# ScalarE program of the expert phase: staging of the per-block expert weights split in two and rescheduled within the block loop

A Trainium2 kernel in raw Bass, reviewed for correctness before it was run.

## The reference

~~~python
import numpy as np
import jax
import jax.numpy as jnp
def _softmax(x, axis=-1):
    return jax.nn.softmax(x, axis=axis)
def _gelu(x):
    return jax.nn.gelu(x, approximate=True)
def _silu(x):
    return jax.nn.silu(x)
def _sigmoid(x):
    return jax.nn.sigmoid(x)
def _layernorm(x, axis=-1, eps=1e-05):
    m = jnp.mean(x, axis=axis, keepdims=True)
    v = jnp.var(x, axis=axis, keepdims=True)
    return (x - m) / jnp.sqrt(v + eps)
def _scatter_add(tgt, idx, src, axis=0):
    return tgt.at[idx].add(src)
def _segment_sum(src, seg, n):
    return jax.ops.segment_sum(src, seg, n)
kernel_name = 'mk_adaln_d1_jaxref_r8_2d99ca'
def setup_inputs(seed: int=0):
    np.random.seed(seed)
    _w = jnp.asarray
    def _L0_attn_setup():
        import jax, jax.numpy as jnp
        import numpy as np
        B, S, D = (2, 256, 128)
        H = 16
        DK = 128
        DV = 128
        EPS = 1e-05
        key = jax.random.key(seed)
        k1, k2, k3, k4 = jax.random.split(key, 4)
        x = jax.random.normal(k1, (B, S, D), dtype=jnp.float32)
        Wq = jax.random.normal(k2, (DK, D), dtype=jnp.float32) * 0.02
        Wk = jax.random.normal(k3, (DK, D), dtype=jnp.float32) * 0.02
        Wv = jax.random.normal(k4, (DV, D), dtype=jnp.float32) * 0.02
        return {'x': x, 'Wq': Wq, 'Wk': Wk, 'Wv': Wv}
    _L0_attn_in = _L0_attn_setup()
    def _L0_ffn_setup():
        import jax, jax.numpy as jnp
        import numpy as np
        B, S, D, H, E, K = (2, 256, 128, 256, 8, 2)
        key = jax.random.key(seed)
        ks = jax.random.split(key, 8)
        s_in = 1.0 / np.sqrt(D)
        s_hid = 1.0 / np.sqrt(H)
        return {'x': jax.random.normal(ks[0], (B, S, D), dtype=jnp.float32), 'w1': jax.random.normal(ks[1], (E, D, H), dtype=jnp.float32) * s_in, 'b1': jax.random.normal(ks[2], (E, H), dtype=jnp.float32) * 0.01, 'w2': jax.random.normal(ks[3], (E, D, H), dtype=jnp.float32) * s_in, 'b2': jax.random.normal(ks[4], (E, H), dtype=jnp.float32) * 0.01, 'w3': jax.random.normal(ks[5], (E, H, D), dtype=jnp.float32) * s_hid, 'b3': jax.random.normal(ks[6], (E, D), dtype=jnp.float32) * 0.01, 'gate_w': jax.random.normal(ks[7], (D, E), dtype=jnp.float32) * s_in}
    _L0_ffn_in = _L0_ffn_setup()
    _L0_c = _w((lambda *s: np.random.randn(*s).astype(np.float32) * 0.05)(16, 128))
    _L0_wmod = _w((lambda *s: np.random.randn(*s).astype(np.float32) * 0.05)(128, 6 * 128) * 128 ** (-0.5))
    _d = {'L0_attn_x': _L0_attn_in['x'], 'L0_attn_Wq': _L0_attn_in['Wq'], 'L0_attn_Wk': _L0_attn_in['Wk'], 'L0_attn_Wv': _L0_attn_in['Wv'], 'L0_ffn_w1': _L0_ffn_in['w1'], 'L0_ffn_b1': _L0_ffn_in['b1'], 'L0_ffn_w2': _L0_ffn_in['w2'], 'L0_ffn_b2': _L0_ffn_in['b2'], 'L0_ffn_w3': _L0_ffn_in['w3'], 'L0_ffn_b3': _L0_ffn_in['b3'], 'L0_ffn_gate_w': _L0_ffn_in['gate_w'], 'L0_c': _L0_c, 'L0_wmod': _L0_wmod}
    _x0 = _d['L0_attn_x']
    _d['L0_attn_x'] = jax.random.normal(jax.random.fold_in(jax.random.key(seed), 1), (16, 512, 128), dtype=_x0.dtype)
    del _x0
    return _d
def reference(L0_attn_x, L0_attn_Wq, L0_attn_Wk, L0_attn_Wv, L0_ffn_w1, L0_ffn_b1, L0_ffn_w2, L0_ffn_b2, L0_ffn_w3, L0_ffn_b3, L0_ffn_gate_w, L0_c, L0_wmod):
    def _L0_attn_ref(x, Wq, Wk, Wv):
        import jax, jax.numpy as jnp
        import numpy as np
        B, S, D = (2, 256, 128)
        H = 16
        DK = 128
        DV = 128
        EPS = 1e-05
        b, s, d = x.shape
        dkh = DK // H
        dvh = DV // H
        Q = (x @ Wq.T).reshape(H, b, s, dkh)
        K = (x @ Wk.T).reshape(H, b, s, dkh)
        V = (x @ Wv.T).reshape(H, b, s, dvh)
        scores = jnp.einsum('hbqd,hbkd->hbqk', Q, K)
        atten = jax.nn.softmax(scores, axis=-1)
        out = jnp.einsum('hbqk,hbkd->hbqd', atten, V).reshape(b, s, -1)
        y = out + x
        mu = jnp.mean(y, axis=(1, 2), keepdims=True)
        var = jnp.var(y, axis=(1, 2), keepdims=True)
        return (y - mu) / jnp.sqrt(var + EPS)
    def _L0_ffn_ref(x, w1, b1, w2, b2, w3, b3, gate_w):
        import jax, jax.numpy as jnp
        import numpy as np
        B, S, D, H, E, K = (2, 256, 128, 256, 8, 2)
        logits = jnp.einsum('bsd,de->bse', x, gate_w)
        top_vals, top_idx = jax.lax.top_k(logits, K)
        gate_scores = jax.nn.softmax(top_vals, axis=-1)
        onehot = jax.nn.one_hot(top_idx, E, dtype=x.dtype)
        w_dense = jnp.einsum('bsk,bske->bse', gate_scores, onehot)
        h = jax.nn.silu(jnp.einsum('bsd,edh->ebsh', x, w1) + b1[:, None, None, :]) * (jnp.einsum('bsd,edh->ebsh', x, w2) + b2[:, None, None, :])
        expert_out = jnp.einsum('ebsh,ehd->ebsd', h, w3) + b3[:, None, None, :]
        return jnp.einsum('ebsd,bse->bsd', expert_out, w_dense)
    x = L0_attn_x
    mod = (_silu(L0_c) @ L0_wmod).reshape(L0_c.shape[0], 6, 1, -1)
    sa, ca, ga, sb, cb, gb = (mod[:, 0], mod[:, 1], mod[:, 2], mod[:, 3], mod[:, 4], mod[:, 5])
    ga = (2 * (ga >= 0) - 1) * jnp.maximum(jnp.abs(ga), 0.25)
    gb = (2 * (gb >= 0) - 1) * jnp.maximum(jnp.abs(gb), 0.25)
    h = _layernorm(x, axis=-1) * (1 + ca) + sa
    x = x + ga * _L0_attn_ref(h, L0_attn_Wq, L0_attn_Wk, L0_attn_Wv)
    h = _layernorm(x, axis=-1) * (1 + cb) + sb
    x = x + gb * _L0_ffn_ref(h, L0_ffn_w1, L0_ffn_b1, L0_ffn_w2, L0_ffn_b2, L0_ffn_w3, L0_ffn_b3, L0_ffn_gate_w)
    return x
_drawn_inputs = setup_inputs
def setup_inputs(seed=0):
    import zlib
    import numpy as np
    out = dict(_drawn_inputs(seed))
    spreads = {}
    factors = {'L0_attn_Wq': 8.0,
     'L0_attn_Wk': 8.0,
     'L0_attn_Wv': 8.0,
     'L0_ffn_b1': 50.381,
     'L0_ffn_b2': 53.035,
     'L0_ffn_b3': 30.673}
    for name, (base, spread) in spreads.items():
        noise = np.random.default_rng([zlib.crc32(name.encode()), seed]).standard_normal(out[name].shape)
        drawn = base * np.exp(spread * noise) if base else spread * noise
        out[name] = jnp.asarray(drawn.astype(out[name].dtype))
    for name, factor in factors.items():
        out[name] = (out[name] * factor).astype(out[name].dtype)
    return out
~~~

## The kernel before

This version passed the check below.

Parts that the change does not touch are left out, as marked.

~~~python
from contextlib import ExitStack
import numpy as np
import concourse.bass as bass
from concourse import mybir
F32 = mybir.dt.float32
BF16 = mybir.dt.bfloat16
F32R = mybir.dt.float32r
U32 = mybir.dt.uint32
I32 = mybir.dt.int32
ALU = mybir.AluOpType
ACT = mybir.ActivationFunctionType
AX_X = mybir.AxisListType.X
P = 128
NB, S, D = 16, 512, 128
HEADS, DK = 16, 8
G = D // DK
TOK = S // HEADS
PARTS = 3
SPREAD = 3
Q_SLOTS = ((0, 0, 0, 2), (1, 0, 1, 2), (2, 0, 0, 1), (2, 1, 0, 1))
K_SLOTS = ((0, 0, 0, 2), (1, 0, 0, 1), (1, 1, 0, 1), (2, 0, 1, 2))
ROWS = 6 * DK
HALF = 64
N8 = HEADS // 2
QUADS = 16
STEPS = 4 * QUADS
LAG = 12
LOADS = 2 * len(Q_SLOTS)
MOVES = 2
PAIR = 2 * TOK
MCOLS = 32
BUFS = 3
TT = S // P
E, HID = 8, 256
HC = HID // P
EPS = 1e-5
BLK = 512
BT = BLK // P
MARKS = (6, 13, NB)
UPTO = [(2 * S * f + E * (BLK - 1)) // BLK for f in MARKS]
FULL = -((E * (BLK - 1) - 2 * S * MARKS[1]) // BLK)
BLOCKS = [FULL, UPTO[2] - FULL]
DONE = [FULL + E, UPTO[1], UPTO[2]]
CAP = NB * S + BLK
SPARE = E * CAP
LEVELS = len(MARKS)
WIDE = D + 2
AT_W, AT_TOKEN = D, D + 1
IDLE_TOKEN = 2 * NB * S
IDLE = 16
IDLE_STEP = 2 * 2 * TT
RING = 7
Y_RING = 4
Y2_RING = 3
FIRST_SUM = 4
LAST_SUMS = MARKS[0]
AT_B1 = HC * D
AT_B2 = AT_B1 + HC
AT_B3 = AT_B2 + HC
W3B = AT_B3 + 1
WCOPY = 4
TWO_ONES = 0x3F803F80
ROOT_GUESS = 0x5F3759DF
ROOT_STEPS = 3
DMA = 16
FRONT = ("x_turn", "q", "k", "v")
def misc_uses(b):
# ... lines 68 to 75 left out
    if b == NB:
        uses = [u for u in uses if u[1] not in ("z_turn", "max_rows") or u[2] == b - 1]
        uses += [(2, "count", 0, 0), (3, "count", 1, 0)]
    return sorted(u for u in uses if 0 <= u[2] < NB)
def misc_table():
    order = [(what, f, 0) for f in range(2) for what in FRONT]
# ... lines 82 to 86 left out
    ]
    return {u: n for n, u in enumerate(order)}
MISC = misc_table()
def misc_index(what, b, g=0):
    return MISC[(what, b, g)]
def mark_of(f):
    return sum(1 for mark in MARKS if f >= mark)
def x_group(b):
    return min(b, 3)
def head(group, h):
    return h % 2, 2 * group + h // 2
def build(nc, x, wqT, wkT, wvT, w1, b1T, w2, b2T, w3, b3, gate_w, cT, wmod, out):
    ctx = ExitStack()
    with ctx:
        def sb(name, shape, dt=F32):
            return ctx.enter_context(nc.sbuf_tensor(name, shape, dt))
        def sem(name):
            return ctx.enter_context(nc.semaphore(name))
        def dram(name, shape, dt=F32):
            return nc.dram_tensor(name, shape, dt, kind="Internal").ap()
# ... lines 107 to 137 left out
        mod_rows = sb("mod_rows", [NB, 3, D])
        bias_sb = sb("bias_sb", [P, 2 * HC + 1, E])
        probs = sb("probs", [P, 8, S])
        x_stats = sb("x_stats", [P, 2, TT, 6])
# ... lines 142 to 211 left out
        block_at_f = sb("block_at_f", [1, max(BLOCKS)])
        block_e = [sb(f"block_e{g}", [1, BLOCKS[g]], I32) for g in range(2)]
        block_at = [sb(f"block_at{g}", [1, BLOCKS[g]], I32) for g in range(2)]
        wmod_row = wmod_sb[0:1].rearrange("p j c -> p (j c)")
# ... lines 216 to 220 left out
        with ExitStack() as attention:
            def pair(i):
                Qt.append(attention.enter_context(nc.sbuf_tensor(f"Qt{i}", [P, N8, S], BF16)))
                Kt.append(attention.enter_context(nc.sbuf_tensor(f"Kt{i}", [P, N8, S], BF16)))
            pair(0)
            Vt = attention.enter_context(nc.sbuf_tensor("Vt", [P, 2, HEADS * 4, 2 * DK], F32))
            v_land = attention.enter_context(nc.sbuf_tensor("v_land", [P, HEADS * 4, DK], F32))
            o_sb = attention.enter_context(nc.sbuf_tensor("o_sb", [P, 2, S], F32))
            x_in = attention.enter_context(nc.sbuf_tensor("x_in", [P, TT, D], F32))
            x_norm = attention.enter_context(nc.sbuf_tensor("x_norm", [P, TT, D], F32))
            hT = attention.enter_context(nc.sbuf_tensor("hT", [P, S], F32))
            v_f = attention.enter_context(nc.sbuf_tensor("v_f", [P, TT, D], F32))
            q_f = attention.enter_context(nc.sbuf_tensor("q_f", [P, S], F32))
            k_f = attention.enter_context(nc.sbuf_tensor("k_f", [P, S], F32))
            q_rest = attention.enter_context(nc.sbuf_tensor("q_rest", [P, S], F32))
            k_rest = attention.enter_context(nc.sbuf_tensor("k_rest", [P, S], F32))
            q_parts = attention.enter_context(nc.sbuf_tensor("q_parts", [P, PARTS, S], BF16))
            k_parts = attention.enter_context(nc.sbuf_tensor("k_parts", [P, PARTS, S], BF16))
# ... lines 239 to 251 left out
        y_rows = [sb(f"y_rows{i}", [P, BT, D]) for i in range(Y_RING)]
        hidden = [probs[:, HC * i:HC * i + HC] for i in range(2)]
        gate_act = [probs[:, 4 + i] for i in range(2)]
        y_sum = probs[:, 6].rearrange("p (t c) -> p t c", t=TT)
        y_gated = probs[:, 7].rearrange("p (t c) -> p t c", t=TT)
        bank = [ctx.enter_context(nc.psum_tensor(f"bank{i}", [P, S], F32)) for i in range(8)]
# ... lines 258 to 391 left out
        def b_is(b, n):
            return isinstance(b, int) and b == n
        def has(b, first, last):
            return not isinstance(b, int) or first <= b <= last
        def later(b, n=1):
            return not isinstance(b, int) or b >= n
        N_CONST = 15
        TABLE = (25, 54)
        IDLE_KNOWN = 30
        N_BLOCKS = sum(BLOCKS)
        def block_at_n(n):
            g = 0 if n < BLOCKS[0] else 1
            return g, n - sum(BLOCKS[:g])
        def sums_at(n):
            b = n - DONE[0] - FIRST_SUM
            return [b] if 0 <= b < LAST_SUMS else []
        def scattered(eng, n):
            eng.wait_ge(s_y_scattered[n % Y_RING], (n // Y_RING + 1) * BT * DMA)
# ... lines 410 to 419 left out
        def set_ones(eng, buf, done):
            for first in (32, HALF + 32):
                eng.memset(Kt[buf][first:first + 32].rearrange("p n q -> p (n q)").bitcast(I32), TWO_ONES)\
                    .then_inc(done, 1)
        @block.sync
        def _(sp):
# ... lines 426 to 539 left out
            def idle_fill(k):
                sp.wait_ge(s_idle_row, k + 2)
                first = SPARE + IDLE_STEP * P * k
                sp.dma_start(rows_dram[first:first + IDLE_STEP * P].rearrange("(p j) c -> p (j c)", p=P),
                             rows[:].rearrange("p f k t c -> p (f k t c)")).then_inc(s_idle_filled, DMA)
            def idle_store():
                sp.wait_ge(s_table, IDLE_KNOWN)
                for e in range(E):
                    at = sp.value_load(idle_at[0:1, e:e + 1], min_val=0, max_val=SPARE)
                    idle = SPARE + e * BLK
                    sp.dma_start(rows_dram[bass.ds(at, BLK)], rows_dram[idle:idle + BLK]).then_inc(s_idle, DMA)
# ... lines 551 to 557 left out
            def row_load(n):
                g, i = block_at_n(n)
                if i == 0:
                    group_ready(g)
                at = sp.value_load(block_at[g][0:1, i:i + 1], min_val=0, max_val=SPARE + (IDLE - 1) * BLK)
                if n >= RING:
                    scattered(sp, n - RING)
# ... lines 565 to 639 left out
            def expert_load():
                for k, src in enumerate((w1, w2)):
                    sp.dma_start(w12_parts[:, :, 1, HID * k:HID * (k + 1)].bitcast(F32), src.rearrange("e i h -> i e h"))\
                        .then_inc(s_expert_w, DMA)
                for c in range(HC):
                    sp.dma_start(w3b_all[:, :, c * D:(c + 1) * D], w3[:, c * P:(c + 1) * P].rearrange("e p d -> p e d"))\
                        .then_inc(s_expert_w, DMA)
                for k, src in enumerate((b1T, b2T)):
                    sp.dma_start(bias_sb[:, HC * k:HC * k + HC], src.rearrange("(c p) e -> p c e", p=P))\
                        .then_inc(s_bias_in, DMA)
                sp.dma_start(bias_sb[:, 2 * HC], b3.rearrange("e d -> d e"), allow_slow_non_contiguous=True)\
                    .then_inc(s_bias_in, DMA)
            front_store(0, "x_turn")
# ... lines 653 to 685 left out
            for b in range(Y2_RING):
                result_load(b)
            for n in range(DONE[0] + RING, N_BLOCKS):
                b = n - DONE[0] - RING
                row_load(n)
                f_store(b)
                if b + Y2_RING < MARKS[0]:
                    result_load(b + Y2_RING)
            stored = N_BLOCKS - DONE[0] - RING
            for b in range(MARKS[0], stored + Y2_RING):
                result_load(b)
# ... lines 697 to 706 left out
        def _(pool):
# ... lines 708 to 730 left out
            def expert_bias():
                pool.wait_ge(s_bias_in, 3 * DMA)
                pool.wait_ge(s_expert_w, (2 + HC) * DMA)
                pool.tensor_copy(w3b_all[:, :, AT_B1:W3B], bias_sb[:].rearrange("p k e -> p e k")).then_inc(s_w3b, 1)
            def split_q(b):
# ... lines 736 to 750 left out
            def relay_v(b, par):
# ... lines 752 to 754 left out
                pool.tensor_copy(Vt[:, par, :, 0:DK], v_land[:]).then_inc(s_v_relaid, 1)
            def x_power(first, last):
                at = slice(TT * first, TT * last)
                pool.wait_ge(s_x_ve, x_group(first) + 1)
                pool.tensor_tensor(x_rstd[:, at], x_ve[:, at], neg_half[:, at], ALU.pow).then_inc(s_x_rstd, 1)
            def f_sums(f):
# ... lines 761 to 974 left out
            def piece(n):
# ... lines 976 to 980 left out
                if n in steps:
                    steps[n]()
            for n in range(N_BLOCKS):
                piece(n)
                scatter_y(n)
        @block.vector
        def _(dve):
# ... lines 988 to 1036 left out
            def front_sum(b):
                dve.wait_ge(s_x_stats, TT * (b + 1))
                for t in range(TT):
                    dve.bn_aggr(x_mv[:, TT * b + t], x_stats[:, b % 2, t]).then_inc(s_x_mv, 1)
            def front_variance(first, last):
                at = slice(TT * first, TT * last)
                dve.wait_ge(s_x_mv, TT * last)
                dve.tensor_scalar(x_ve[:, at], x_mv[:, at, 1], EPS, None, ALU.add).then_inc(s_x_ve, 1)
            def front_shift(first, last):
                at = slice(TT * first, TT * last)
                dve.wait_ge(s_x_rstd, x_group(first) + 1)
                dve.scalar_tensor_tensor(x_shift[:, at], x_mv[:, at, 0], -1.0, x_rstd[:, at], ALU.mult, ALU.mult)\
                    .then_inc(s_x_shift, 1)
# ... lines 1050 to 1259 left out
            def table_blocks(g, v):
# ... lines 1261 to 1268 left out
                put(dve.tensor_scalar(block_e_f[:, 0:nb], block_e_f[:, 0:nb], float(E - 1), None, ALU.min))
                put(dve.tensor_copy(block_e[g][:], block_e_f[:, 0:nb]))
                put(dve.tensor_tensor(past, past, jump[:, 0:j].unsqueeze(1).broadcast_to([1, nb, j]), ALU.mult))
                put(dve.tensor_reduce(block_at_f[:, 0:nb], past, AX_X, ALU.add))
# ... lines 1273 to 1374 left out
            def rest(n):
                dve.wait_ge(s_ht_first, n + 1)
                if n >= 2:
                    dve.wait_ge(s_up, HC * (n - 1))
                dve.tensor_tensor(ht_rest[n % 2][:], ht_bank[:], ht_first[n % 2][:].bitcast(F32), ALU.subtract)\
                    .then_inc(s_ht_rest, 1)
            def gate(n, c):
                u = HC * n + c
                dve.wait_ge(s_act, u + 1)
                if n >= 2:
# ... lines 1385 to 1411 left out
            rest(1)
            for c in range(HC):
                gate(0, c)
            for n in range(N_BLOCKS):
                if n + 2 < N_BLOCKS:
                    rest(n + 2)
                if n + 1 < N_BLOCKS:
                    gate(n + 1, 0)
                if n:
                    weigh(n - 1)
                if n + 1 < N_BLOCKS:
                    gate(n + 1, 1)
                piece(n)
            weigh(N_BLOCKS - 1)
            for b in range(sum(len(sums_at(n)) for n in range(N_BLOCKS)), NB):
                finish(b)
        @block.scalar
        def _(act):
            act.wait_ge(s_c, DMA)
            act.activation(c_silu[:], c_sb[:], ACT.Silu).then_inc(s_c_silu, 1)
            def evacuate(what, b, g=0):
                act.wait_ge(s_misc_full, misc_index(what, b, g) + 1)
                if what == "x_turn":
                    if later(b):
                        act.wait_ge(s_h_stored, b * DMA)
                    ins = act.activation(hT[:], misc[:], ACT.Identity, bias=mod[:, 0, bass.ds(b, 1)],
                                         scale=mod[:, 1, bass.ds(b, 1)])
                if what == "q":
                    if later(b):
                        act.wait_ge(s_split_q[1], b)
                    ins = act.activation(q_f[:], misc[:], ACT.Copy)
                if what == "k":
                    if later(b):
                        act.wait_ge(s_split_k[1], b)
                    ins = act.activation(k_f[:], misc[:], ACT.Copy)
                if what == "v":
                    if later(b):
                        act.wait_ge(s_v_stored, b * DMA)
                    ins = act.activation(v_f[:].rearrange("p t c -> p (t c)"), misc[:], ACT.Copy)
                if what == "max_rows":
                    if g or later(b):
                        act.wait_ge(s_max_moved, (2 * b + g) * MOVES * DMA)
                    ins = act.activation(max_rows[:], misc_bf[0:PARTS * MCOLS, 0:P], ACT.Copy)
                if what == "h_turn":
                    if later(b):
                        act.wait_ge(s_misc_full, misc_index("logits", b - 1) + 1)
                    ins = act.activation(h2T[:], misc[:], ACT.Copy)
                ins.then_inc(s_misc_read, 1)
            def front_norm(b, tiles):
                if tiles[0] == 0:
                    act.wait_ge(s_x_in, (b + 1) * DMA)
                    act.wait_ge(s_x_shift, x_group(b) + 1)
                    if later(b):
                        act.wait_ge(s_misc_full, misc_index("x_turn", b - 1) + 1)
                for t in tiles:
                    act.activation(x_norm[:, t], x_in[:, t], ACT.Identity, bias=x_shift[:, TT * b + t:TT * b + t + 1],
                                   scale=x_rstd[:, TT * b + t:TT * b + t + 1]).then_inc(s_x_norm, 1)
            def end_z(b):
                act.wait_ge(s_y_shift, b + 1 if b < NB - 1 else NB - 1)
                if later(b):
                    act.wait_ge(s_misc_full, misc_index("z_turn", b - 1) + 1)
                act.activation(z[:], y[:], ACT.Identity, bias=y_shift[:], scale=y_scale[:]).then_inc(s_z, 1)
            def max_move(b, side):
                act.wait_ge(s_misc_read, misc_index("max_rows", b, side) + 1)
                for a in range(2):
                    row, at = HALF * a + ROWS, PARTS * MCOLS // 2 * a
                    act.dma_start(Qt[b % BUFS][row:row + PARTS, 4 * side:4 * side + 4]
                                  .rearrange("i n (c p) -> i (n c) p", p=P),
                                  max_rows[at:at + PARTS * MCOLS // 2]).then_inc(s_max_moved, DMA)
            def exps(b, j, halfway):
                if j >= 2 or later(b):
                    act.wait_ge(s_pv, b * QUADS + j - 1)
                for k in range(4):
                    n = b * STEPS + 4 * j + k
                    act.wait_ge(s_b, n + 1)
                    act.activation(probs[:, 4 * (j % 2) + (k ^ 1)], score_b[n % 3][:], ACT.Exp).then_inc(s_exp, 1)
                    if k == 1:
                        halfway()
            def copy_o(b, g):
                act.wait_ge(s_pv, b * QUADS + 4 * g + 4)
                if g >= 2 or later(b):
                    act.wait_ge(s_o_stored[g % 2], (2 * b + g // 2) * DMA)
                act.activation(o_sb[:, g % 2], pv_bank[:], ACT.Copy).then_inc(s_o, 1)
            def o_store(b, g):
                act.wait_ge(s_o, 4 * b + g + 1)
                act.dma_start(o_dram[b % 2, :, g], o_sb[:, g % 2]).then_inc(s_o_stored[g % 2], DMA)
            def front_gap(f):
                act.wait_ge(s_gap, f + 1)
                if f:
                    act.wait_ge(s_score, 3 * f)
                act.activation(gap_exp[:], top_gap[:], ACT.Exp, scale=-1.0).then_inc(s_gap_exp, 1)
            def expert_first(i):
                act.wait_ge(s_expert_w, (2 + HC) * DMA)
                at = slice(E // WCOPY * i, E // WCOPY * (i + 1))
                act.activation(w12_parts[:, at, 0], w12_parts[:, at, 1].bitcast(F32), ACT.Copy).then_inc(s_w_first, 1)
            def front_norm2(f, tiles):
                act.wait_ge(s_f_shift, f + 1)
                if f:
                    act.wait_ge(s_f_scaled, f)
                for t in tiles:
                    act.activation(f_norm[:, t], x2_out[:, t], ACT.Identity, bias=f_shift[:, t:t + 1],
                                   scale=f_rstd[:, t:t + 1]).then_inc(s_f_norm, 1)
            def stage(b, par):
                def before(r):
                    for q, what, ub, g in misc_uses(b):
                        if q == r - 1 and what == "max_rows":
                            max_move(ub, g)
                    if r == 3 and has(b, 3, NB):
                        front_norm2(b - 3, (0, 1))
                    if r == 13 and has(b, 1, WCOPY):
                        expert_first(b - 1)
                    if r == 14 and has(b, 2, NB - 1):
                        end_z(b - 2)
                    if r == 10 and has(b, 3, NB):
                        front_gap(b - 3)
                def halfway(r):
                    for q, what, ub, g in misc_uses(b):
                        if q == r and what in ("x_turn", "q", "k", "v", "max_rows", "h_turn"):
                            evacuate(what, ub, g)
                    if r == 3 and has(b, 3, NB):
                        front_norm2(b - 3, (2, 3))
                    done = r - 1 + QUADS - LAG
                    if 1 <= r <= LAG + 1 and done % 4 == 0 and has(b, 1, NB):
                        o_store(b - 1, done // 4 - 1)
                for r in range(QUADS):
                    before(r)
                    if r < LAG and has(b, 1, NB):
                        exps(b - 1, r + QUADS - LAG, lambda: halfway(r))
                    elif r >= LAG and has(b, 0, NB - 1):
                        exps(b, r - LAG, lambda: halfway(r))
                    else:
                        halfway(r)
                    if r <= LAG and (r + QUADS - LAG) % 4 == 0 and has(b, 1, NB):
                        copy_o(b - 1, (r + QUADS - LAG) // 4 - 1)
            front_norm(0, range(TT))
            act.wait_ge(s_mod, 1)
            for what in FRONT:
                evacuate(what, 0)
            front_norm(1, range(TT))
            for what in FRONT:
                evacuate(what, 1)
            front_norm(2, range(TT))
            over_stages(act, stage)
            def piece(n):
                steps = {
                    1: lambda: front_norm2(NB - 2, range(TT)), 2: lambda: row_copy(NB - 2),
                    5: lambda: (end_z(NB - 1), evacuate("h_turn", NB - 2)), 7: lambda: front_norm2(NB - 1, range(TT)),
                    8: lambda: front_gap(NB - 2), 9: lambda: (row_copy(NB - 1), evacuate("h_turn", NB - 1)),
                    11: lambda: front_gap(NB - 1),
                }
                if n in steps:
                    steps[n]()
            def row_copy(f):
                act.wait_ge(s_h_row, 2 * f + 1)
                act.activation(rows[:, f % 2, 1, :, 0:D], rows[:, f % 2, 0, :, 0:D], ACT.Copy).then_inc(s_h_row, 1)
            def first(n):
                act.wait_ge(s_ht, n + 1)
                if n >= 2:
                    act.wait_ge(s_up, HC * (n - 1))
                act.activation(ht_first[n % 2][:], ht_bank[:], ACT.Copy).then_inc(s_ht_first, 1)
            def weights(n):
                g, i = block_at_n(n)
                if i == 0:
                    act.wait_ge(s_table, TABLE[g])
                e = act.value_load(block_e[g][0:1, i:i + 1], min_val=0, max_val=E - 1)
                if n >= 2:
                    act.wait_ge(s_up, HC * (n - 1))
                act.activation(w12_cur[n % 2][:].rearrange("p j c -> p (j c)"),
                               w12_parts[:, bass.ds(e, 1)].rearrange("p o j c -> p (o j c)").bitcast(F32), ACT.Copy)\
                    .then_inc(s_w12_cur, 1)
                if n >= 3:
                    act.wait_ge(s_down, n - 2)
                act.activation(w3b_cur[n % 3][:], w3b_all[:, bass.ds(e, 1)].rearrange("p o c -> p (o c)"), ACT.Copy)\
                    .then_inc(s_w3b_cur, 1)
            def silu(n, c):
                u = HC * n + c
                act.wait_ge(s_up, u + 1)
                act.wait_ge(s_w3b_cur, n + 1)
                if n:
                    act.wait_ge(s_hid, u - 1)
                act.activation(gate_act[c], up_gate[c][:], ACT.Silu, bias=w3b_cur[n % 3][:, AT_B1 + c:AT_B1 + c + 1])\
                    .then_inc(s_act, 1)
            def out_bias(n):
                act.wait_ge(s_down, n + 1)
                if n:
                    act.wait_ge(s_y_back, n)
                act.activation(yt[:], yt_bank[:], ACT.Identity, bias=w3b_cur[n % 3][:, AT_B3:AT_B3 + 1]).then_inc(s_yt, 1)
            act.wait_ge(s_w_rest, 2)
            act.wait_ge(s_w3b, 1)
            first(0)
            weights(0)
            first(1)
            weights(1)
            for c in range(HC):
                silu(0, c)
            for n in range(N_BLOCKS):
                if n:
                    out_bias(n - 1)
                if n + 2 < N_BLOCKS:
                    first(n + 2)
                if n + 1 < N_BLOCKS:
                    for c in range(HC):
                        silu(n + 1, c)
                if n + 2 < N_BLOCKS:
                    weights(n + 2)
                piece(n)
            out_bias(N_BLOCKS - 1)
        @block.tensor
        def _(pe):
            pe.wait_ge(s_wmod, DMA)
            pe.wait_ge(s_c_silu, 1)
            for j in range(6):
                ins = pe.matmul(bank[0][:, j * NB:(j + 1) * NB], wmod_sb[:, j], c_silu[:], start=True, stop=True)
            ins.then_inc(s_mod_mm, 1)
            def fill(what, b, g=0):
                n = misc_index(what, b, g)
                if n:
                    pe.wait_ge(s_misc_read, n)
                if what == "x_turn":
                    pe.wait_ge(s_x_norm, TT * (b + 1))
                    for t in range(TT):
                        ins = pe.transpose(misc[:, P * t:P * t + P], x_norm[:, t], ident[:])
                if what in ("q", "k"):
                    w = wq_sb if what == "q" else wk_sb
                    ins = pe.matmul(misc[:], w[:], hT[:], start=True, stop=True)
                if what == "v":
                    for t in range(TT):
                        ins = pe.matmul(misc[:, P * t:P * t + P], hT[:, P * t:P * t + P], wv_sb[:],
                                        start=True, stop=True)
                if what == "max_rows":
                    pe.wait_ge(s_split_max[3], 2 * b + g + 1)
                    ins = pe.transpose(misc_bf[0:PARTS * MCOLS, 0:P], max_parts[:].rearrange("p a i n -> p (a i n)"),
                                       ident_bf[:])
                if what == "mean":
                    pe.wait_ge(s_y_mv, b + 1)
                    ins = pe.matmul(misc[:, 0:1], mean_mat[:], y_mv[:, 0:1], start=True, stop=True)
                if what == "var":
                    pe.wait_ge(s_y_sq, b + 1)
                    ins = pe.matmul(misc[:, 0:1], mean_mat[:], y_sq[:], start=True, stop=True)
                if what == "z_turn":
                    pe.wait_ge(s_z, b + 1)
                    for t in range(TT):
                        ins = pe.transpose(misc[:, P * t:P * t + P], z[:, P * t:P * t + P], ident[:])
                if what == "h_turn":
                    pe.wait_ge(s_h_row, 2 * b + 1)
                    for t in range(TT):
                        ins = pe.transpose(misc[:, P * t:P * t + P], rows[:, b % 2, 0, t, 0:D], ident[:])
                if what == "logits":
                    for t in range(TT):
                        ins = pe.matmul(misc[:, E * t:E * t + E], h2T[:, P * t:P * t + P], gw_sb[:],
                                        start=True, stop=True)
                if what == "pos":
                    pe.wait_ge(s_ahead, (TT + 1) * (b + 1))
                    pe.matmul(misc[:, 0:TT * E], before[:], hits[:].rearrange("p t e -> p (t e)"), start=True, stop=False)
                    ins = pe.matmul(misc[:, 0:TT * E], ones[:], ahead[:, b % 2].rearrange("p t e -> p (t e)"),
                                    start=False, stop=True)
                if what == "count":
                    pe.wait_ge(s_ahead, (TT + 1) * MARKS[b])
                    ins = pe.matmul(misc[:, 0:E], ones[:], in_all[:, b], start=True, stop=True)
                ins.then_inc(s_misc_full, 1)
            def pass_a(b, r, h):
                g, c = r // 4, r % 4
                a, n = head(g, h)
                first = HALF * a
                m = b * STEPS + 4 * r + h
                if r + h == 0:
                    pe.wait_ge(s_q_landed[b % 2], (b // 2 + 1) * LOADS * DMA)
                    pe.wait_ge(s_k_landed[b % 2], (b // 2 + 1) * LOADS * DMA)
                if m >= 3:
                    pe.wait_ge(s_max, m - 2)
                pe.matmul(score_a[m % 3][:], Qt[b % BUFS][first:first + ROWS, n, P * c:P * c + P],
                          Kt[b % BUFS][first:first + ROWS, n], start=True, stop=True).then_inc(s_a, 1)
            def pass_b(b, j, k):
                g, c = j // 4, j % 4
                a, n = head(g, k ^ 1)
                first = HALF * a
                m = b * STEPS + 4 * j + k
                if j % 8 == 0 and k == 0:
                    pe.wait_ge(s_max_moved, (2 * b + j // 8 + 1) * MOVES * DMA)
                if m >= 3:
                    pe.wait_ge(s_exp, m - 2)
                pe.matmul(score_b[m % 3][:], Kt[b % BUFS][first:first + ROWS + PARTS, n, P * c:P * c + P],
                          Qt[b % BUFS][first:first + ROWS + PARTS, n], start=True, stop=True).then_inc(s_b, 1)
            def values(b, par, j):
                g, c = j // 4, j % 4
                pe.wait_ge(s_exp, b * STEPS + 4 * j + 4)
                if j == 0:
                    pe.wait_ge(s_v_relaid, b + 1)
                if c == 0 and (g or later(b)):
                    pe.wait_ge(s_o, 4 * b + g)
                for h in range(4):
                    a, n = head(g, h)
                    ins = pe.matmul(pv_bank[32 * h:32 * h + 2 * DK, :], Vt[:, par, 4 * (N8 * a + n) + c],
                                    probs[:, 4 * (j % 2) + h],
                                    start=(c == 0), stop=(c == 3), tile_position=(0, 32 * h))
                ins.then_inc(s_pv, 1)
            def stage(b, par):
                for r in range(QUADS):
                    for h in range(4):
                        if has(b, 0, NB - 1):
                            pass_a(b, r, h)
                        if r < LAG and has(b, 1, NB):
                            pass_b(b - 1, r + QUADS - LAG, h)
                        if r >= LAG and has(b, 0, NB - 1):
                            pass_b(b, r - LAG, h)
                        if h == 1:
                            for q, what, ub, g in misc_uses(b):
                                if q == r:
                                    fill(what, ub, g)
                    if r <= LAG and has(b, 1, NB):
                        values(b - 1, 1 - par, r + QUADS - LAG - 1)
                    if r > LAG and has(b, 0, NB - 1):
                        values(b, par, r - LAG - 1)
            pe.wait_ge(s_const, N_CONST)
            fill("x_turn", 0)
            pe.wait_ge(s_mod, 1)
            pe.wait_ge(s_w, 4 * DMA)
            for j in range(3):
                ins = pe.transpose(bank[1][0:NB, D * j:D * j + D], mod[:, 3 + j], ident[:])
            ins.then_inc(s_mod_turn, 1)
            for f in range(2):
                for what in FRONT:
                    if (what, f) != ("x_turn", 0):
                        fill(what, f)
            pe.wait_ge(s_mod_rows, 1)
            over_stages(pe, stage)
            def piece(n):
                steps = {
                    8: lambda: fill("pos", NB - 2), 11: lambda: fill("pos", NB - 1),
                }
                if n in steps:
                    steps[n]()
            def middle(n):
                steps = {
                    0: lambda: fill("z_turn", NB - 2), 3: lambda: fill("mean", NB - 1), 4: lambda: fill("var", NB - 1),
                    5: lambda: fill("h_turn", NB - 2), 6: lambda: fill("z_turn", NB - 1), 7: lambda: fill("logits", NB - 2),
                    9: lambda: fill("h_turn", NB - 1), 10: lambda: fill("logits", NB - 1), 12: lambda: fill("count", 2),
                }
                if n in steps:
                    steps[n]()
            def turn(n):
                pe.wait_ge(s_row_in[n % RING], (n // RING + 1) * DMA)
                if n:
                    pe.wait_ge(s_ht_rest, n)
                for t in range(BT):
                    ins = pe.transpose(ht_bank[:, P * t:P * t + P], row_in[n % RING][:, t, 0:D], ident[:])
                ins.then_inc(s_ht, 1)
            def up(n, c):
                u = HC * n + c
                if c == 0:
                    pe.wait_ge(s_ht_rest, n + 1)
# ... lines 1763 to 1772 left out
            def down(n):
                pe.wait_ge(s_hid, HC * (n + 1))
                pe.wait_ge(s_w3b_cur, n + 1)
                if n:
                    pe.wait_ge(s_yt, n)
                for c in range(HC):
                    ins = pe.matmul(yt_bank[:], w3b_cur[n % 3][:, D * c:D * c + D], hidden[n % 2][:, c],
                                    start=(c == 0), stop=(c == HC - 1))
                ins.then_inc(s_down, 1)
            def back(n):
# ... lines 1783 to 1792 left out
            turn(1)
            for c in range(HC):
                up(0, c)
            for n in range(N_BLOCKS):
                if n + 2 < N_BLOCKS:
                    turn(n + 2)
                if n + 1 < N_BLOCKS:
                    up(n + 1, 0)
                middle(n)
                if n:
                    back(n - 1)
                if n + 1 < N_BLOCKS:
                    up(n + 1, 1)
                down(n)
                piece(n)
            back(N_BLOCKS - 1)
def kernel(**inputs):
    import concourse.bacc as _bacc
# ... lines 1811 to 1821 left out
    args = {n[3:]: nc.dram_tensor(n, v.shape, F32, kind="ExternalInput").ap() for n, v in laid.items()}
    args["out"] = nc.dram_tensor("out", (NB, S, D), F32, kind="ExternalOutput").ap()
    build(nc, **args)
    return _run(nc, [laid], core_ids=[0]).results[0]["out"]
~~~

## The change

The ScalarE copies of the selected expert's weights are split into a register load of the expert index, the copy into `w12_cur` and the copy into `w3b_cur`. For block n+2 the index load and the `w12_cur` copy now open iteration n, so TensorE has its up-projection weights well before it needs them. The `w3b_cur` copy sits between the two `silu` calls of block n+1 and fills time in which ScalarE would otherwise wait for the second half of the up-projection. The arithmetic and the semaphore counts per block stay the same.

~~~diff
--- before.py
+++ after.py
@@ -1568,18 +1568,20 @@
                 act.wait_ge(s_ht, n + 1)
                 if n >= 2:
                     act.wait_ge(s_up, HC * (n - 1))
                 act.activation(ht_first[n % 2][:], ht_bank[:], ACT.Copy).then_inc(s_ht_first, 1)
-            def weights(n):
+            def pick_expert(n):
                 g, i = block_at_n(n)
                 if i == 0:
                     act.wait_ge(s_table, TABLE[g])
-                e = act.value_load(block_e[g][0:1, i:i + 1], min_val=0, max_val=E - 1)
+                return act.value_load(block_e[g][0:1, i:i + 1], min_val=0, max_val=E - 1)
+            def weights_in(n, e):
                 if n >= 2:
                     act.wait_ge(s_up, HC * (n - 1))
                 act.activation(w12_cur[n % 2][:].rearrange("p j c -> p (j c)"),
                                w12_parts[:, bass.ds(e, 1)].rearrange("p o j c -> p (o j c)").bitcast(F32), ACT.Copy)\
                     .then_inc(s_w12_cur, 1)
+            def weights_out(n, e):
                 if n >= 3:
                     act.wait_ge(s_down, n - 2)
                 act.activation(w3b_cur[n % 3][:], w3b_all[:, bass.ds(e, 1)].rearrange("p o c -> p (o c)"), ACT.Copy)\
                     .then_inc(s_w3b_cur, 1)
@@ -1597,24 +1599,29 @@
                     act.wait_ge(s_y_back, n)
                 act.activation(yt[:], yt_bank[:], ACT.Identity, bias=w3b_cur[n % 3][:, AT_B3:AT_B3 + 1]).then_inc(s_yt, 1)
             act.wait_ge(s_w_rest, 2)
             act.wait_ge(s_w3b, 1)
-            first(0)
-            weights(0)
-            first(1)
-            weights(1)
+            for n in range(2):
+                first(n)
+                e = pick_expert(n)
+                weights_in(n, e)
+                weights_out(n, e)
             for c in range(HC):
                 silu(0, c)
             for n in range(N_BLOCKS):
+                if n + 2 < N_BLOCKS:
+                    e = pick_expert(n + 2)
+                    weights_in(n + 2, e)
                 if n:
                     out_bias(n - 1)
                 if n + 2 < N_BLOCKS:
                     first(n + 2)
                 if n + 1 < N_BLOCKS:
-                    for c in range(HC):
-                        silu(n + 1, c)
+                    silu(n + 1, 0)
                 if n + 2 < N_BLOCKS:
-                    weights(n + 2)
+                    weights_out(n + 2, e)
+                if n + 1 < N_BLOCKS:
+                    silu(n + 1, 1)
                 piece(n)
             out_bias(N_BLOCKS - 1)
         @block.tensor
         def _(pe):
~~~

## The check

The check is the build for the chip, then a run in the instruction-level simulator with its race detector on. The run must end, and the outputs must be finite and agree with the reference within bounds. The ways it can end:

A. it passes
B. a data race: two accesses to the same memory (SBUF, PSUM or DRAM) that nothing orders, a PSUM bank conflict among them
C. a semaphore race: a wait that different increments can meet, or an increment or clear that is not ordered with a wait and can change what the wait sees
D. deadlock or hang: instructions wait on each other for ever, whether the build finds the cycle, the simulator stops, or the run times out
E. NaN or inf turns up in an output or on the way
F. wrong values: finite, but they differ from the reference by more than the check allows
G. a read of memory that was never written or still holds another tile's data, or an access out of bounds
H. the build refuses the kernel: no space, an operand or instruction that the hardware rules do not allow, or a check of the builder such as low-precision accumulation
I. the chip stops the program with an error

## The review, before the run

**Constants.** `UPTO` is [19, 33, 39] and `FULL` is 19. So `BLOCKS` is [19, 20], `N_BLOCKS` is 39, and the second table group starts at block 19.

**`w12_cur[n % 2]`.** ScalarE writes it and TensorE's `up` reads it.
- At the top of iteration n, `weights_in(n + 2, e)` waits for `s_up >= 2(n+1)`, so both halves of `up(n)`, the last user of that slot, are done.
- The wait cannot block anew. `silu(n,1)` in the previous iteration (`silu(0,1)` before the loop) already waited for `u + 1 = 2n+2`.

**Early `s_w12_cur`.** Its increment used to imply that `silu(n+1, *)` had finished; now it does not.
- This matters if `up(n+2,c)` relied on it before overwriting `up_gate[c]`. Those lines of `up` are left out.
- The other up-projection bank, read by VectorE's `gate(n+1,c)`, was never covered by `s_w12_cur`, because ScalarE waits only for `gate(n,c)` there. `up` must therefore already wait for the gate.
- `gate` waits `s_act >= u + 1`, so that wait covers the `silu` read too, if it precedes both sets of matmuls.

**`w3b_cur[(n+2) % 3]`, the same slot as block n-1.** Its readers are `down(n-1)`, `gate(n-1)`, `silu(n-1)` and `out_bias(n-1)`.
- `weights_out` waits `s_down >= n`, which covers `down(n-1)`.
- `down(n-1)` waited `s_hid >= 2n`, which covers `gate(n-1)` and, through `s_act`, `silu(n-1)`.
- `out_bias(n-1)` runs earlier in the same iteration on ScalarE and reads column `AT_B3`.
- Before the change a semaphore path also ordered that read: `s_yt`, `back(n-1)`, `up(n+1,1)`, then the wait in `silu(n+1,1)`. Now `weights_out` follows only `silu(n+1,0)`, which needs `up(n+1,0)`, issued before `back(n-1)`.
- What remains is program order on one engine, write after read. The Trainium skill's PSUM page calls the ScalarE queue strict FIFO. Two full activations, `first(n+2)` and `silu(n+1,0)`, also stand between the read and the write.
- The same-engine hazard that needs a semaphore is read after write, and `silu` keeps it: `act.wait_ge(s_w3b_cur, n + 1)`. This is the place that deserves the least trust.

**`silu(n+1,1)` after `weights_out(n+2)`.** It reads slot (n+1) % 3 while the copy writes (n+2) % 3, so the slots are distinct. `weights_out(n+1)` ran one iteration earlier.

**Deadlock at the table.** `pick_expert(19)` now waits for `s_table >= 54` at the top of iteration 17, before `out_bias(16)`, `first(19)` and `silu(18, *)`.
- TensorE's iteration 17 starts with `turn(19)`, which needs `row_load(19)`, which needs `block_at[1]` from the same table.
- `first(19)` waits for that turn. `back(16)` and `down(17)`, the uses of `out_bias(16)`, come after it on TensorE.
- So in the passing version the table was already complete without anything from ScalarE's iteration 17. The earlier wait closes no cycle.

**Other waits.** `weights_out` waits for `s_down >= n`, which `out_bias(n-1)` has already met. The relative order of `out_bias`, `first`, `silu(n+1,0)`, `silu(n+1,1)` and `piece` is unchanged, so the misc-bank fills and evacuations see the same sequence.

**Counts.** Two copies of each kind run before the loop and 37 inside it (n = 0..36), giving 39 increments each for `s_w12_cur` and `s_w3b_cur`. The tail iterations 37 and 38 skip both the definition and the use of `e`.

**Register `e`.** It lives from `pick_expert` to `weights_out` of one iteration, and no second load happens in between. The bounds and `bass.ds(e, 1)` are as before.

**Startup.** The `range(2)` loop issues the same order as the old four calls.

**Numerics, shapes, dtypes.** Every activation has the same operands as before. Nothing unwritten is read.

Chances: A 83%, B 10%, C 1%, D 3%, E 0.5%, F 1%, G 0.5%, H 0.5%, I 0.5%.

Forecast: A

## The result

The version failed with a data race.

~~~text
RaceCondition: Single-core race (core 0)
WRITE(w3b_cur0) without proper synchronization with prior op READ(w3b_cur0) which is Activation instruction #1442, but this WRITE is only synchronized with Activation instructions through #1439.
Prior Instruction I-12151 : ACT Activation wait:S[s_down]>=1 out=[dt.float32@yt_set:[[512, 128], [1, 512]]] in=[dt.float32@bank4_set:[[512, 128], [1, 512]], dt.float32@w3b_cur0_set+260:[[261, 128], [1, 1]], 1, 0] func=ActivationFunctionType.Identity  update:S[s_yt]++1
Current Instruction I-12166 : ACT Activation out=[dt.float32@w3b_cur0_set:[[261, 128], [1, 261]]] in=[dt.float32@w3b_all_set:R[Activation_tmp_12164][[2088, 128], [1, 261]], 0, 1, 0] func=ActivationFunctionType.Copy  update:S[s_w3b_cur]++1
~~~

## The repair

A later version passed the same check. Against the failing version:

~~~diff
--- before.py
+++ after.py
@@ -1577,18 +1577,19 @@
             def weights_in(n, e):
                 if n >= 2:
                     act.wait_ge(s_up, HC * (n - 1))
                 act.activation(w12_cur[n % 2][:].rearrange("p j c -> p (j c)"),
                                w12_parts[:, bass.ds(e, 1)].rearrange("p o j c -> p (o j c)").bitcast(F32), ACT.Copy)\
                     .then_inc(s_w12_cur, 1)
             def weights_out(n, e):
                 if n >= 3:
                     act.wait_ge(s_down, n - 2)
+                    act.wait_ge(s_yt, n - 2)
                 act.activation(w3b_cur[n % 3][:], w3b_all[:, bass.ds(e, 1)].rearrange("p o c -> p (o c)"), ACT.Copy)\
                     .then_inc(s_w3b_cur, 1)
             def silu(n, c):
                 u = HC * n + c
                 act.wait_ge(s_up, u + 1)
                 act.wait_ge(s_w3b_cur, n + 1)
                 if n:
                     act.wait_ge(s_hid, u - 1)
                 act.activation(gate_act[c], up_gate[c][:], ACT.Silu, bias=w3b_cur[n % 3][:, AT_B1 + c:AT_B1 + c + 1])\
~~~

## Why

**The place.** The tool names a write and an earlier read of `w3b_cur0`, both on ScalarE.
- The read is `out_bias(0)`. It writes `yt`, and its `wait:S[s_down]>=1` is `act.wait_ge(s_down, n + 1)` with n = 0. Its bias lies at offset 260, and `AT_B3` is 2·128 + 2 + 2 = 260.
- The write fills all 261 columns (`W3B`) of slot 0. The first reuse of slot 0 after that read is `weights_out(3)`, since 3 % 3 = 0.

**The order on ScalarE.** In iteration 1 the changed loop issues `weights_in(3)`, `out_bias(0)`, `first(3)`, `silu(2,0)`, `weights_out(3)`, `silu(2,1)`. The write needs proof that `out_bias(0)` has completed, such as a wait that follows from `s_yt >= 1`. Each wait after `out_bias(0)` and before the write falls short:
- `first(3)` waits for `s_ht >= 4` and `s_up >= 4`. TensorE issues `turn(3)` and both halves of `up(1)` before `back(0)`.
- `silu(2,0)` waits for `s_up >= 5`, `s_w3b_cur >= 3` and `s_hid >= 3`. TensorE issues `up(2,0)` before `back(0)`. The other two reach back to `weights_out(2)` and `gate(1,0)`.
- `weights_out(3)` waits for `s_down >= 1`. That is the condition `out_bias(0)` itself waits for, so it proves nothing about its end.

The first TensorE wait on `s_yt` in printed code is in `down(1)`, after `up(2,0)` and `back(0)`.

**The message's numbers.** If they count activations, #1442 is `out_bias(0)`, #1441 `weights_in(3)`, #1440 `silu(1,1)` and #1439 `weights_out(2)`. That fits `silu(2,0)` waiting for `s_w3b_cur >= 3`. How the tool numbers instructions is not shown.

**Why the old order passed.** Both `silu` calls came before `weights`. `silu(2,1)` waits for `s_up >= 6`, so for `up(2,1)`, which TensorE issues after `back(0)`. `back(0)` transposes `yt`, so it must wait for `s_yt >= 1`; its lines are left out, so this link is inferred. The change moved the `w3b_cur` copy ahead of `silu(n + 1, 1)` and so ahead of the wait that carried the order. The wait lines in the copy were kept, but they had never covered this read alone.

**The repair.** One line is added: `act.wait_ge(s_yt, n - 2)`.
- The slot's former block is n-3, and `out_bias(n-3)` raises `s_yt` to n-2, so the count is exact.
- `out_bias(n-3)` stands earlier in ScalarE's own order, so the wait cannot block for ever.
- The line is a true ordering on completion, not a way round the check. The run that passed shows that the race detector accepts it.
- With it, `act.wait_ge(s_down, n - 2)` is implied, because `out_bias(n-3)` waited for the same value. It stays and does no harm.

**What has nothing to do with it.** The split into `pick_expert` and `weights_in`, the early `w12_cur` copy and the startup loop are unchanged in the repaired version.

**Not settled.** The tool reports one pair. The same arithmetic leaves every reuse from block 3 on without order, but only the first was reported. Moving `weights_out` back behind `silu(n + 1, 1)` should also restore the order (not run).

## On a chip

Harm on a chip looks unlikely, though no chip run is shown. The Trainium skill's PSUM page calls the ScalarE queue strict FIFO, and its "ScalarE: Activation LUTs" page puts the overlap of back-to-back activations at about 93 ns. Here two 512-column activations stand between the read and the write, so in this order mainly the checker objects; a shorter distance would have less margin.

## The review in hindsight

The review found the right buffer and the right pair of accesses. It worked out the lost path through `s_yt`, `back(n-1)` and `up(n+1,1)`, and named the spot as the one that deserves the least trust. It gave B only 10% and chose A.

The finding "What remains is program order on one engine, write after read" was right. The step that went wrong is the one that closed it: "The same-engine hazard that needs a semaphore is read after write". That assumed the race detector accepts issue order on one engine as an ordering. Strict FIFO and two activations in between are arguments about the chip. The check asks whether something orders the two accesses, and the review had already shown that no semaphore path did.

The code allowed the question to be put in numbers. The write to slot 0 for block 3 needs `s_yt >= 1`, and its only own wait is `s_down >= 1`, the start condition of `out_bias(0)`. The version that passed had a completion path for this pair and the new one had none. That difference should have carried the forecast.

The review's other closed points, the `w12_cur` move, the early table wait and the counts, held: the repaired version keeps them and passes.

## What to carry to other kernels

When a copy into a ring buffer moves earlier, list every reader of the slot's former contents, those on the same engine included, and find for each a wait that proves its completion. A wait kept in the moved code may have been enough only because a neighbouring instruction's wait carried the rest. Issue order on one engine did not satisfy this race detector for a write after a read. A wait on the reader's own completion semaphore, with the count worked out from the ring depth, did.
